# A change to a kernel

A Trainium2 kernel in raw Bass. Each change is traced through the code before it is run; then its result is given, and at the end why.

## The inputs

From the reference program:

~~~python
kernel_name = 'mk_flamingo_gated_d2_seqx_r8_63ba83'
~~~

The reference program's inputs, by name, type and shape:

~~~text
x: float32 [64, 64, 128]
ctx_1024: float32 [64, 64, 128]
g_xattn: float32 [2]
g_ffn: float32 [2]
L0_xattn_Wq: float32 [128, 128]
L0_xattn_bq: float32 [128]
L0_xattn_Wk: float32 [128, 128]
L0_xattn_bk: float32 [128]
L0_xattn_Wv: float32 [128, 128]
L0_xattn_bv: float32 [128]
L0_ffn_centroids: float32 [8, 128]
L0_ffn_ln_g: float32 [8, 128]
L0_ffn_ln_b: float32 [8, 128]
L0_ffn_w1: float32 [8, 512, 128]
L0_ffn_b1: float32 [8, 512]
L0_ffn_w2: float32 [8, 128, 512]
L0_ffn_b2: float32 [8, 128]
L1_xattn_Wq: float32 [128, 128]
L1_xattn_bq: float32 [128]
L1_xattn_Wk: float32 [128, 128]
L1_xattn_bk: float32 [128]
L1_xattn_Wv: float32 [128, 128]
L1_xattn_bv: float32 [128]
L1_ffn_wg_red: float32 [16, 128]
L1_ffn_wg: float32 [8, 16]
L1_ffn_w1: float32 [8, 128, 512]
L1_ffn_b1: float32 [8, 512]
L1_ffn_w2: float32 [8, 512, 128]
L1_ffn_b2: float32 [8, 128]
~~~

## The kernel

This version passes the check below. Parts that the changes do not touch are left out, as marked.

~~~python
from contextlib import ExitStack
import concourse.bass as bass
from concourse import mybir
F32 = mybir.dt.float32
BF16 = mybir.dt.bfloat16
I32 = mybir.dt.int32
ALU = mybir.AluOpType
ACT = mybir.ActivationFunctionType
X_AXIS = mybir.AxisListType.X
P = 128
EPS = 1e-5
GATE_EPS = 1e-4
EMPTY = 8192
WQ, WK, BQ, BK, GAINS, WV, WVT, BV, BVROW, GATE, EXTRA = 0, 128, 256, 257, 258, 262, 390, 518, 519, 647, 655
PACK = EXTRA + P
# ... lines 16 to 18 left out
def build(nc, t, out):
    B, S, D = t["x"].shape
    E = t["L0_ffn_centroids"].shape[0]
    F = t["W2_0"].shape[1] // E
    R = t["L1_ffn_wg_red"].shape[0]
    TOK = B * S
    TILES = TOK // P
    GT = 4
    G = TILES // GT
    W = GT * D
    SEQ = W // S
    FC = F // P
    ST = TILES + E - 1
    SW = F + FC + 2 + D
    KW = S + E
# ... lines 34 to 36 left out
    BATCHES = [(g * GT, (g + 1) * GT) for g in range(G)]
    NB = len(BATCHES)
# ... lines 39 to 44 left out
    assert NS + E // 2 == CHUNK - 1 and D == P and S * 2 == P and GT * TILES == P and ST % CHUNK == 0 and BATCHES[EARLY][1] - (E - 1) == CHUNK
# ... lines 46 to 49 left out
    with ExitStack() as ctx:
        def sb(name, shape, dt=F32):
            return ctx.enter_context(nc.sbuf_tensor(name, shape, dt))
        def sem(name):
            return ctx.enter_context(nc.semaphore(name))
        X = sb("X", [P, TILES, D + E])
        ROW = sb("ROW", [P, TILES, RW])
# ... lines 57 to 59 left out
        pack = [sb(f"pack{l}", [P, PACK]) for l in range(2)]
        tanh_g, half_g, neg_g = sb("tanh_g", [P, 4]), sb("half_g", [P, 1]), sb("neg_g", [P, 1])
        wsum, nb = sb("wsum", [P, 2]), sb("nb", [P, 2])
        wqp = [sb(f"wqp{l}", [P, D]) for l in range(2)]
        MT = [sb(f"MT{l}", [P, D]) for l in range(2)]
        kb = sb("kb", [P, 2])
        WvX = [sb(f"WvX{l}", [P, D + E]) for l in range(2)]
# ... lines 67 to 73 stand in the diff
        base = sb("base", [P, BMAX, E], BF16)
        iota_e = sb("iota_e", [P, E])
        to_full, to_count = sb("to_full", [P, E]), sb("to_count", [P, E])
        iota_s = sb("iota_s", [P, ST])
        minus_half = sb("minus_half", [P, 2, 3 * GT])
        inv_d = sb("inv_d", [P, 1])
# ... lines 80 to 82 left out
        K0 = [sb(f"K0{i}", [P, SEQ, KW]) for i in range(2)]
        V0 = [sb(f"V0{i}", [P, GT, VW]) for i in range(2)]
        K1 = sb("K1", [P, 2 * SEQ, KW])
        V1 = sb("V1", [P, TILES, VW])
        pr = [sb(f"pr{i}", [P, GT, S]) for i in range(2)]
# ... lines 88 to 120 left out
        bank = [ctx.enter_context(nc.psum_tensor(f"bank{i}", [P, 512], F32)) for i in range(6)]
        pO = ctx.enter_context(nc.psum_tensor("pO", [P, 2, 512], F32))
        pT, pS, pK, pV, pP = bank[0], bank[1], bank[2], bank[3:5], bank[5]
        pS3 = pS[:, 0:GT * KW].rearrange("p (j c) -> p j c", j=GT)
# ... lines 125 to 127 left out
        s_x = [sem(f"s_xin{g}") for g in range(G)]
        s_ctx = [sem(f"s_ctxin{g}") for g in range(G)]
        s_w2 = [sem(f"s_w2{l}") for l in range(2)]
        s_const, s_ident = sem("s_const"), sem("s_ident")
        s_dummy = sem("s_dummy")
        s_tanh, s_center, s_wqp, s_mt, s_mtc, s_gc, s_gcc, s_wvg, s_wvx, s_biasx, s_kgate = (
            sem(n) for n in ("s_tanh", "s_center", "s_wqp", "s_mt", "s_mtc", "s_gc", "s_gcc", "s_wvg", "s_wvx", "s_biasx", "s_kgate"))
        s_wsq, s_nsq, s_nmax, s_rn, s_gt = (sem(n) for n in ("s_wsq", "s_nsq", "s_nmax", "s_rn", "s_gt"))
# ... lines 136 to 155 left out
        def n(l, g):
            return l * G + g + 1
        def nb_(l, b):
            return l * NB + b + 1
# ... lines 160 to 175 left out
        def _(sp):
# ... lines 177 to 186 left out
            sp.dma_start(pack[1][:, :], t["pack1"]).then_inc(s_pack[1], 16)
            for g in range(2, G):
                load_x(0, g)
                load_ctx(g)
            for l in range(2):
                sp.dma_start(W2[l][:, :], t[f"W2_{l}"]).then_inc(s_w2[l], 16)
# ... lines 193 to 245 left out
            for g in range(G):
# ... lines 247 to 250 left out
        def _(pool):
            pool.memset(ident[:, :], 0.0).then_inc(s_ident, 1)
            pool.memset(minus_half[:, :, :], -0.5).then_inc(s_const, 1)
            pool.wait_ge(s_ident, 1)
            pool.affine_select(out=ident[:, :], in_=ident[:, :], compare_op=ALU.not_equal, fill=1.0, base=0,
                               pattern=[[-1, P]], channel_multiplier=1).then_inc(s_ident, 1)
            pool.memset(ones[:, :], 1.0).then_inc(s_const, 1)
            pool.memset(inv_d[:, :], 1.0 / D).then_inc(s_const, 1)
            pool.wait_ge(s_const, 3)
            def pow_a(l, g, count=1):
# ... lines 261 to 276 stand in the diff
                      allow_small_or_imprecise_dtypes=True).then_inc(s_const, 1)
            pool.iota(base[:, :, :], [[0, BMAX], [REGION, E]], base=0, channel_multiplier=0,
                      allow_small_or_imprecise_dtypes=True).then_inc(s_const, 1)
            pool.memset(oh[0][:, 0, :], 0.0).then_inc(s_const, 1)
            pool.memset(pad_rows[:, :], 0.0).then_inc(s_const, 1)
            pool.wait_ge(s_const, 13)
# ... lines 283 to 287 left out
            pool.iota(to_count[:, :], [[-REGION * P, E]], base=P - 1, channel_multiplier=0,
                      allow_small_or_imprecise_dtypes=True).then_inc(s_const, 1)
            pool.iota(iota_s[:, :], [[1, ST]], base=0, channel_multiplier=0,
                      allow_small_or_imprecise_dtypes=True).then_inc(s_const, 1)
            pool.memset(V1[:, :, VW - 1:VW], 1.0).then_inc(s_const, 1)
            pool.iota(to_full[:, :], [[-REGION * P, E]], base=0, channel_multiplier=0,
# ... lines 294 to 299 stand in the diff
                both = (2, 1)[l]
                pool.tensor_tensor(ROW[:, t0:t1, C0:C0 + both].rearrange("p t c -> p c t"), pinB[:, 0:both, t0:t1],
                                   minus_half[:, 0:both, 0:t1 - t0], ALU.pow).then_inc(s_powB, 1)
            def scatter_rows(l, first, end):
                for tt in range(first, end):
                    b = next(k for k, (_, t1) in enumerate(BATCHES) if tt < t1)
# ... lines 306 to 312 left out
            def attention(l):
                if l == 1:
                    pow_a(1, 0)
                    pow_a(1, 1)
                for i in range(G):
                    made = stats_in_step(l, i - 1)
                    if made and (l == 0 or i > 1):
                        pow_a(l, made[0], len(made))
                    if (l, i) == (1, 0):
                        pow_a(1, 2)
                        pow_a(1, 3, 2)
# ... lines 324 to 329 left out
            def tail(l):
                first = (G - 2) * GT
                scatter_rows(l, first, first + 2)
                pow_b(l, NB - 1)
# ... lines 334 to 346 left out
        def _(act):
            act.dma_start(pack[0][:, 0:WV], t["pack0"][:, 0:WV]).then_inc(s_pack[0], 16)
            act.dma_start(pack[0][:, WV:PACK], t["pack0"][:, WV:PACK]).then_inc(s_pack0b, 16)
            act.wait_ge(s_pack[0], 16)
            act.activation(tanh_g[:, :], pack[0][:, GAINS:GAINS + 4], ACT.Tanh).then_inc(s_tanh, 1)
            def prep_key(l):
                act.wait_ge(s_mt, l + 1)
                act.copy(MT[l][:, :], pP[:, 0:D])
                act.copy(kb[:, l:l + 1], pP[:, D:D + 1]).then_inc(s_mtc, 1)
            def prep_value(l):
                act.wait_ge(s_tanh, 1)
                if l == 0:
                    act.wait_ge(s_pack0b, 16)
                else:
                    act.wait_ge(s_pack[1], 16)
                act.activation(WvX[l][:, 0:D], pack[l][:, WVT:WVT + D], ACT.Copy, scale=tanh_g[:, l:l + 1]
                               ).then_inc(s_wvx, 1)
            def evict_k(l, g):
                act.wait_ge(s_K, n(l, g))
                if l == 0:
                    wait_group(act, s_S, 0, g - 2)
                    act.wait_ge(s_mtc, 1)
                    to = K0[g % 2][:, :, 0:S]
                else:
                    act.wait_ge(s_mtc, 2)
                    wait_group(act, s_S, 1, g - 2)
                    to = K1[:, (g % 2) * SEQ:(g % 2 + 1) * SEQ, 0:S]
                act.activation(to, pK[:, :].rearrange("p (q s) -> p q s", q=SEQ), ACT.Identity,
                               bias=kb[:, l:l + 1]).then_inc(s_kc, 1)
            def columns(l, b):
                t0, t1 = BATCHES[b]
                if l == 0:
                    act.wait_ge(s_powB, nb_(0, b))
                    act.activation(ROW[:, t0:t1, C2], ROW[:, t0:t1, R0], ACT.Identity, bias=ones[:, 0:1],
                                   scale=tanh_g[:, 2:3])
                    act.wait_ge(s_z, nb_(0, b))
                    act.activation(th[:, t0:t1], zz[:, t0:t1], ACT.Tanh, scale=0.5).then_inc(s_cact_th, 1)
                    act.wait_ge(s_cact_th, b + 1)
                    act.activation(ROW[:, t0:t1, C4], th[:, t0:t1], ACT.Identity, bias=half_g[:, 0:1],
                                   scale=half_g[:, 0:1]).then_inc(s_cact, 1)
# ... lines 387 to 389 left out
            def normalise(l, c):
                act.wait_ge(s_nm, n(l, c))
                wait_group(act, s_T, l, c - 2)
                for j in range(GT):
                    tt = c * GT + j
                    ins = act.activation(xn[c % 2][:, j, :], X[:, tt, 0:D], ACT.Identity,
                                         bias=nmA[:, tt:tt + 1], scale=rA[:, tt:tt + 1])
                ins.then_inc(s_xn, 1)
            def evict_queries(l, c):
                act.wait_ge(s_T, n(l, c))
                wait_group(act, s_S, l, c - 2)
                act.wait_ge(s_const, 3)
                act.activation(xnT[c % 2][:, :], pT[:, :], ACT.Identity, bias=inv_d[:, 0:1]).then_inc(s_xTc, 1)
            def attention(l):
# ... lines 404 to 414 stand in the diff
                    normalise(1, 0)
                    evict_queries(1, 0)
                    normalise(1, 1)
                for i in range(G):
                    act.wait_ge(s_max, n(l, i))
                    wait_group(act, s_PT, l, i - 2)
                    for j in range(GT):
# ... lines 422 to 431 stand in the diff
                        act.wait_ge(s_const, N_CONST)
                    pP3 = pP[0:S, :].rearrange("p (j c) -> p j c", j=GT)
                    for h in range(2):
                        part = slice(h * S, (h + 1) * S)
                        ins = act.copy(prT[i % 2][part, :, part], pP3[:, :, part])
                    ins.then_inc(s_pTc, 1)
                    if i + 1 < G:
# ... lines 439 to 449 stand in the diff
                    at = l * ST + s
                    act.wait_ge(s_h, at + 1)
                    if at >= 3:
                        act.wait_ge(s_y, at - 2)
                    for c in range(FC):
                        part = slice(c * P, (c + 1) * P)
                        ins = act.activation(hT[s % 3][:, part], pH[s % 3][:, part], func,
                                             bias=stage[s % NS][:, F + c:F + c + 1])
                    ins.then_inc(s_hTc, 1)
                    if l == 0:
# ... lines 460 to 463 left out
                        act.activation(x2b[s % 2][:, :], r[:, 0:D], ACT.Identity, bias=r[:, C3:C3 + 1],
                                       scale=r[:, C2:C2 + 1]).then_inc(s_x2, 1)
                    if (l, s) == (0, 3):
                        columns(0, NB - 1)
# ... lines 468 to 472 left out
        def _(dve):
            chain = [0]
            def mark(ins):
                chain[0] += 1
                ins.then_inc(s_dve, 1)
                return chain[0]
            def after(value):
                dve.wait_ge(s_dve, value)
            def link(ins):
                after(mark(ins))
            def prep_query(l):
                dve.wait_ge(s_pack[l], 16)
                wq = pack[l][:, WQ:WQ + D]
                link(dve.reduce_sum(wsum[:, l:l + 1], wq, X_AXIS))
                link(dve.scalar_tensor_tensor(nb[:, l:l + 1], wsum[:, l:l + 1], -1.0 / D, pack[l][:, BQ:BQ + 1],
                                              ALU.mult, ALU.add))
                dve.tensor_scalar(wqp[l][:, :], wq, nb[:, l:l + 1], D ** -0.5 if l == 0 else 1.0,
                                  ALU.add, ALU.mult).then_inc(s_wqp, 1)
            def prep_center():
                dve.wait_ge(s_ident, 2)
                dve.tensor_scalar(center[:, :], ident[:, :], -1.0 / D, None, ALU.add).then_inc(s_center, 1)
# ... lines 494 to 523 stand in the diff
                if l == 0:
                    wait_group(dve, s_PV, 0, g - 2)
                src = (pO[:, 0, :], pO[:, 1, :]) if l == 1 and g % 2 else pV
                for h in range(2):
                    to = V0[g % 2][:, 2 * h:2 * h + 2, 0:D + E] if l == 0 else V1[:, g * GT + 2 * h:g * GT + 2 * h + 2, 0:D + E]
                    ins = dve.tensor_tensor(to, src[h][:, 0:2 * (D + E)].rearrange("p (j c) -> p j c", j=2),
                                            biasx[l][:, :].unsqueeze(1).to_broadcast([P, 2, D + E]), ALU.add)
                ins.then_inc(s_vc, 1)
            def stats_a(l, g):
                dve.wait_ge(s_x[g], 16 * (l + 1))
                for tt in range(g * GT, (g + 1) * GT):
                    ins = dve.bn_stats(bnA[:, tt, :], X[:, tt, 0:D])
                link(ins)
                for tt in range(g * GT, (g + 1) * GT):
                    ins = dve.bn_aggr(mvA[:, tt, :], bnA[:, tt, :])
                link(ins)
                dve.tensor_scalar(pinA[:, tiles_of(g)], mvA[:, tiles_of(g), 1], EPS, None, ALU.add).then_inc(s_stA, 1)
            def shift_a(l, g):
                part = tiles_of(g)
                dve.wait_ge(s_powA, n(l, g))
                dve.scalar_tensor_tensor(nmA[:, part], mvA[:, part, 0], -1.0, rA[:, part], ALU.mult, ALU.mult
                                         ).then_inc(s_nm, 1)
            def route_pick(l, b, scored=None):
# ... lines 547 to 550 left out
                of_e = iota_e[:, :].unsqueeze(1).to_broadcast(te)
# ... lines 552 to 557 left out
                root = mark(dve.tensor_tensor(rAi[:, sl], pinA[:, sl], rA[:, sl], ALU.mult))
                if scored is not None:
                    ss = slice(*BATCHES[scored])
                    dve.wait_ge(s_cact, nb_(l, scored))
                    sums = mark(dve.reduce_sum(gsum[:, ss], ge[:, ss, :], X_AXIS))
# ... lines 563 to 565 left out
                done = mark(dve.tensor_tensor(lg[:, sl, :], xg[:, sl, :], rAi[:, sl].unsqueeze(2).to_broadcast(te), ALU.mult))
                if scored is not None:
                    after(sums)
                    sums = mark(dve.reciprocal(grec[:, ss], gsum[:, ss]))
                part_stats(t0 + 1)
                after(done)
                done = mark(dve.tensor_tensor(lg[:, sl, :], lg[:, sl, :], ROW[:, sl, OG:OG + E], ALU.add))
                part_stats(t0 + 2)
                after(done)
                done = mark(dve.reduce_max(top[:, sl], lg[:, sl, :], X_AXIS))
                if scored is not None:
                    after(sums)
                    dve.tensor_scalar(ROW[:, ss, C4], grec[:, ss], tanh_g[:, 3:4], None, ALU.mult).then_inc(s_cols, 1)
                stats = mark(part_stats(t0 + 3))
                after(done)
                done = mark(dve.tensor_tensor(hit[:, sl, :], lg[:, sl, :], top[:, sl].unsqueeze(2).to_broadcast(te), ALU.is_equal))
# ... lines 582 to 584 left out
                done = mark(dve.tensor_tensor(hit[:, sl, :], hit[:, sl, :], of_e, ALU.mult))
                whole_stats(t0 + 1)
                after(done)
                done = mark(dve.tensor_reduce(first[:, sl], hit[:, sl, :], X_AXIS, ALU.min))
                whole_stats(t0 + 2)
                stats = mark(whole_stats(t0 + 3))
                after(done)
                dve.tensor_tensor(oh[b][:, 1:, :], first[:, sl].unsqueeze(2).to_broadcast(te), of_e, ALU.is_equal
                                  ).then_inc(s_oh, 1)
                after(stats)
                if l == 0:
                    dve.tensor_scalar(pinB[:, 0, sl], ROW[:, sl, VAR], 1.0 + EPS, EPS * EPS, ALU.mult, ALU.add)
                dve.tensor_scalar(pinB[:, 1 - l, sl], ROW[:, sl, VAR], EPS, None, ALU.add).then_inc(s_pinB, 1)
                if b + 1 < NB:
                    dve.wait_ge(s_oh, nb_(l, b))
                    if l == 1:
                        dve.wait_ge(s_rank, nb_(0, NB - 1))
                    with nc.allow_low_precision(reason="counts up to TILES are exact in bfloat16"):
                        dve.reduce_sum(oh[b + 1][:, 0, :], oh[b][:, :, :].rearrange("p s e -> p e s"), X_AXIS
                                       ).then_inc(s_acc, 1)
            def route_slot(l, b):
# ... lines 606 to 608 left out
                if b == NB - 1:
                    dve.wait_ge(s_tot, 2 * l + 2)
                if b == EARLY:
                    dve.wait_ge(s_tot, 2 * l + 1)
                    dve.tensor_tensor(fcnt_i[:, :], pS[0:1, pT0:pT0 + E], to_full[0:1, :], ALU.add).then_inc(s_full, 1)
                pr3 = pS[:, pR0:pR0 + (t1 - t0) * E].rearrange("p (j e) -> p j e", e=E)
                link(dve.tensor_tensor(picked[:, sl, :], oh[b][:, 1:, :], pr3, ALU.mult))
                with nc.allow_low_precision(reason="one of the E terms is a whole number, the others are zero"):
                    dve.reduce_sum(slot[:, sl], picked[:, sl, :], X_AXIS).then_inc(s_slot, 1)
            def route_columns(l, b):
# ... lines 619 to 623 left out
                if l == 1:
                    ready = mark(dve.tensor_tensor(gd[:, sl, :], lg[:, sl, :], top[:, sl].unsqueeze(2).to_broadcast(te),
                                                   ALU.subtract))
                dve.wait_ge(s_powB, nb_(l, b))
                if l == 0:
                    dve.tensor_tensor(zz[:, sl], top[:, sl], ROW[:, sl, R0], ALU.mult).then_inc(s_z, 1)
                    dve.scalar_tensor_tensor(ROW[:, sl, C3], ROW[:, sl, C1], neg_g[:, :], ROW[:, sl, R0],
                                             ALU.mult, ALU.mult).then_inc(s_cols, 1)
                else:
                    after(ready)
                    dve.tensor_tensor(gd[:, sl, :], gd[:, sl, :], ROW[:, sl, C0:C0 + 1].to_broadcast(te), ALU.mult
                                      ).then_inc(s_z, 1)
            def route_score(l, b):
# ... lines 637 to 641 left out
                dve.tensor_scalar(ROW[:, sl, C4], grec[:, sl], tanh_g[:, 3:4], None, ALU.mult).then_inc(s_cols, 1)
            def residual(l, i):
                part = tiles_of(i)
                dve.wait_ge(s_PV, n(l, i))
                pO4 = pO[:, :, 0:2 * VW].rearrange("p b (j c) -> p b j c", j=2)
# ... lines 647 to 650 left out
                for j in range(GT):
                    tt = i * GT + j
                    ins = dve.scalar_tensor_tensor(ROW[:, tt, 0:D + E], pO4[:, j // 2, j % 2, 0:D + E], rden[:, tt:tt + 1],
                                                   X[:, tt, :], ALU.mult, ALU.add)
                ins.then_inc(s_x1, 1)
            def early_table(l):
# ... lines 657 to 659 left out
                ready = mark(dve.tensor_tensor_scan(fend[:, :], ones[0:1, 0:E], full[:, :], 0.0, ALU.mult, ALU.add))
                dve.tensor_scalar(fskip[:, :], full[:, :], -1.0, float(REGION), ALU.mult, ALU.add)
                after(ready)
                te = [1, CHUNK, E]
                link(dve.tensor_tensor(fpast[:, :, :], iota_s[0:1, 0:CHUNK].unsqueeze(2).to_broadcast(te),
                                       fend[:, :].unsqueeze(1).to_broadcast(te), ALU.is_ge))
                dve.reduce_sum(eid_f[:, 0:CHUNK], fpast[:, :, :], X_AXIS)
                link(dve.tensor_tensor(fjump[:, :, :], fpast[:, :, :], fskip[:, :].unsqueeze(1).to_broadcast(te), ALU.mult))
# ... lines 668 to 671 left out
            def early_taken(l):
# ... lines 673 to 675 left out
                mark(dve.tensor_scalar(iota_l[:, :], iota_s[0:1, 0:LATER], taken[:, 0:1], None, ALU.add))
            def later_counts(l):
                dve.wait_ge(s_tot, 2 * l + 2)
                tot = pS[0:1, pT0:pT0 + E]
# ... lines 680 to 683 left out
                dve.tensor_tensor_scan(tend[:, :], ones[0:1, 0:E], tcnt[:, :], 0.0, ALU.mult, ALU.add)
                link(dve.tensor_tensor(skip[:, :], shift_e[:, :], tcnt[:, :], ALU.subtract))
            def later_table(l):
                te = [1, LATER, E]
                part = slice(CHUNK, ST)
                link(dve.tensor_tensor(past[:, :, :], iota_s[0:1, 0:LATER].unsqueeze(2).to_broadcast(te),
                                       tend[:, :].unsqueeze(1).to_broadcast(te), ALU.is_ge))
                dve.reduce_sum(eid_f[:, part], past[:, :, :], X_AXIS)
                link(dve.tensor_tensor(jump[:, :, :], past[:, :, :], skip[:, :].unsqueeze(1).to_broadcast(te), ALU.mult))
                dve.tensor_scalar(eid[:, part], eid_f[:, part], float(E - 1), None, ALU.min)
                link(dve.reduce_sum(blk_f[:, part], jump[:, :, :], X_AXIS))
# ... lines 695 to 713 stand in the diff
                else:
                    for i in range(4):
                        dve.wait_ge(s_sc[i], 16 * BATCHES[EARLY][1] // 4)
                        dve.wait_ge(s_scl[i], 16 * (TILES - BATCHES[EARLY][1]) // 4)
                    for g in range(G - 3):
                        evict_v(1, g)
                    stats_a(1, 0)
                    evict_v(1, G - 3)
                    shift_a(1, 0)
                    stats_a(1, 1)
                    evict_v(1, G - 2)
                    evict_v(1, G - 1)
                    shift_a(1, 1)
                for i in range(G):
                    dve.wait_ge(s_S, n(l, i))
                    dve.reduce_max(nmx[:, tiles_of(i)], pS3[:, :, 0:S], X_AXIS, negate=True).then_inc(s_max, 1)
                    b = batch_after(i - 1)
# ... lines 731 to 738 stand in the diff
                        route_slot(l, b)
                        if b == EARLY + 1:
                            early_table(l)
# ... lines 742 to 750 stand in the diff
            def make_hat(l, s):
                at = l * ST + s
                r = rows[s % NR]
                dve.wait_ge(s_row[s % NR], 16 * uses(l, s, NR))
                if at >= 3:
                    dve.wait_ge(s_rt, at - 2)
                dve.tensor_scalar(hat[s % 3][:, :], r[:, 0:D], r[:, C1:C1 + 1], r[:, C0:C0 + 1],
                                  ALU.subtract, ALU.mult).then_inc(s_hat, 1)
            def mlp(l):
                def make_rT(s):
                    at = l * ST + s
                    dve.wait_ge(s_rt, at + 1)
                    if at >= 3:
                        dve.wait_ge(s_h, at - 2)
                    px = pX[s % 2][:, 0:P]
                    if l == 0:
                        stg = stage[s % NS]
                        dve.wait_ge(s_stage[s % NS], 16 * uses(0, s, NS))
                        dve.tensor_scalar(rT[s % 3][:, :], px, stg[:, F + FC:F + FC + 1],
                                          stg[:, F + FC + 1:F + FC + 2], ALU.mult, ALU.add).then_inc(s_rtc, 1)
                    else:
                        dve.tensor_copy(rT[s % 3][:, :], px).then_inc(s_rtc, 1)
                def make_out(s):
                    at = l * ST + s
# ... lines 775 to 778 left out
                    dve.wait_ge(s_y, at + 1)
                    dve.tensor_tensor(yb[s % 2][:, :], pO[:, s % 2, 0:D], stage[s % NS][:, F + FC + 2:SW], ALU.add
                                      ).then_inc(s_yb, 1)
                    if at >= NO:
                        dve.wait_ge(s_done[s % NO], 16 * (uses(l, s, NO) - 1))
                    dve.wait_ge(s_yb, at + 1)
                    if l == 0:
                        dve.wait_ge(s_x2, s + 1)
                    dve.scalar_tensor_tensor(ob[s % NO][:, :], yb[s % 2][:, :], r[:, C4:C4 + 1], residue,
                                             ALU.mult, ALU.add).then_inc(s_out, 1)
                route_pick(l, NB - 1, NB - 2 if l == 1 else None)
                route_slot(l, NB - 1)
                for i in range(-4, ST + 1):
# ... lines 792 to 797 left out
                    if i == -4:
                        route_columns(l, NB - 1)
# ... lines 800 to 803 left out
                    if i == 1 and l == 1:
                        route_score(1, NB - 1)
# ... lines 806 to 810 left out
        def _(pe):
            def prep_mt(l):
                pe.wait_ge(s_wqp, l + 1)
                if l == 1:
                    pe.wait_ge(s_mtc, 1)
                pe.matmul(pP[:, 0:D], pack[l][:, WK:WK + D], wqp[l][:, :], start=True, stop=True)
                pe.matmul(pP[:, D:D + 1], wqp[l][:, :], pack[l][:, BK:BK + 1], start=True, stop=True).then_inc(s_mt, 1)
            def prep_gate(l):
                if l == 0:
                    pe.wait_ge(s_center, 1)
                    pe.wait_ge(s_pack0b, 16)
# ... lines 822 to 832 stand in the diff
                pe.matmul(pO[:, 1, 0:E], ones[0:R, :], wsq[0:R, :], start=True, stop=True)
                pe.matmul(pO[:, 1, E:2 * E], pack[1][0:R, EXTRA:EXTRA + D], pack[1][0:R, GATE:GATE + E],
                          start=True, stop=True).then_inc(s_nsq, 1)
            def project_k(l, g):
                if l == 0:
                    pe.wait_ge(s_ctx[g], 16)
# ... lines 839 to 841 left out
            def project_v(l, g):
                to = (pO[:, 0, :], pO[:, 1, :]) if l == 1 and g % 2 else pV
                if l == 1 and g == 1:
                    pe.wait_ge(s_yb, ST)
                pe.wait_ge(s_wvx, l + 1)
                pe.wait_ge(s_biasx, l + 1)
                wait_group(pe, s_vc, l, g - 1 - l)
                vw = D + E
                for h in range(2):
                    for j in range(2):
                        at = g * W + (2 * h + j) * P
                        ins = pe.matmul(to[h][:, j * vw:(j + 1) * vw], ctxT[:, at:at + P], WvX[l][:, :],
                                        start=True, stop=True)
                ins.then_inc(s_V, 1)
            def turn_queries(l, g):
                pe.wait_ge(s_xn, n(l, g))
                wait_group(pe, s_xTc, l, g - 1)
                for j in range(GT):
                    ins = pe.transpose(pT[:, j * P:(j + 1) * P], xn[g % 2][:, j, :], ident[:, :])
                ins.then_inc(s_T, 1)
            def scores(l, g):
                pe.wait_ge(s_xTc, n(l, g))
                if l == 0:
                    pe.wait_ge(s_kc, g + 1)
                    pe.wait_ge(s_kgate, 1)
                    pe.wait_ge(s_gcc, 1)
                else:
                    pe.wait_ge(s_kc, n(1, g))
                    pe.wait_ge(s_kgate, 2)
                wait_group(pe, s_exp, l, g - 1)
                done = [b for b, (_, t1) in enumerate(BATCHES) if t1 <= (g - 1) * GT]
                if done or l == 1:
                    pe.wait_ge(s_slot, nb_(l, done[-1]) if done else NB)
                if l == 1 and g == 0:
                    pe.wait_ge(s_eid, 2)
                    pe.wait_ge(s_vc, 2 * G)
                for j in range(GT):
                    for h in range(2):
                        at = j * P + h * S
                        q = 2 * j + h
                        keys = K0[g % 2][:, q, :] if l == 0 else K1[:, (g % 2) * SEQ + q, :]
                        ins = pe.matmul(pS[h * S:(h + 1) * S, j * KW:(j + 1) * KW], xnT[g % 2][:, at:at + S], keys,
                                        start=True, stop=True)
                ins.then_inc(s_S, 1)
            def turn_probs(l, g):
# ... lines 887 to 889 left out
                    pe.wait_ge(s_mtc, 2)
                for j in range(GT):
                    ins = pe.transpose(pP[0:S, j * P:(j + 1) * P], pr[g % 2][:, j, :], ident[:, :])
                ins.then_inc(s_PT, 1)
            def weigh_values(l, g):
                pe.wait_ge(s_pTc, n(l, g))
# ... lines 896 to 903 stand in the diff
                                    start=True, stop=True)
                ins.then_inc(s_PV, 1)
            def ranks(l, b):
                t0, t1 = BATCHES[b]
                k = t1 - t0
                pe.wait_ge(s_oh, nb_(l, b))
                wait_group(pe, s_exp, l, min(t1 // GT, G - 1))
                if l * (NB - 1) + b >= 1:
                    pe.wait_ge(s_acc, l * (NB - 1) + b)
                if l == 0 and b == 0:
                    pe.wait_ge(s_const, N_CONST)
                def region(first, count):
                    return pS[:, pR0 + first * E:pR0 + (first + count) * E]
                def slots(first, count):
                    return oh[b][:, first:first + count, :].rearrange("p s e -> p (s e)")
                pe.matmul(region(0, k), before[:, :], slots(1, k), start=True, stop=False)
                pe.matmul(region(0, k), ones_b[:, :], base[:, 0:k, :].rearrange("p s e -> p (s e)"), start=False, stop=False)
                for shift in range(1, k + 1):
                    ins = pe.matmul(region(shift - 1, k + 1 - shift), ones_b[:, :], slots(0, k + 1 - shift),
                                    start=False, stop=shift == k)
                ins.then_inc(s_rank, 1)
                if b in (EARLY, NB - 1):
                    tot = pS[:, pT0:pT0 + E]
                    pe.matmul(tot, ones_b[:, :], base[:, 0, :], start=True, stop=False)
                    for s in range(k + 1):
                        ins = pe.matmul(tot, ones_b[:, :], oh[b][:, s, :], start=False, stop=s == k)
                    ins.then_inc(s_tot, 1)
# ... lines 931 to 942 left out
            def attention(l):
                if l == 0:
                    pe.wait_ge(s_ident, 2)
                    for k in range(10):
                        pe.matmul(pO[:, 0, 0:P], ident[:, :], ident[:, :], start=True, stop=True)
                    pe.wait_ge(s_pack[0], 16)
                    prep_mt(0)
# ... lines 950 to 959 stand in the diff
                        if g == G - 3:
                            project_k(1, 0)
                        if g == G - 2:
                            fill_time(3)
                    fill_time(3)
# ... lines 965 to 992 stand in the diff
                    if at >= 2:
                        pe.wait_ge(s_rtc, at - 1)
                    pe.transpose(pX[s % 2][:, 0:P], hat[s % 3][:, :], ident[:, :]).then_inc(s_rt, 1)
                def first_product(s):
                    at = l * ST + s
                    pe.wait_ge(s_rtc, at + 1)
# ... lines 999 to 1004 stand in the diff
                    ins.then_inc(s_h, 1)
                def second_product(s):
                    at = l * ST + s
                    if s == 0:
                        wait_group(pe, s_x1, l, G - 1)
                    pe.wait_ge(s_hTc, at + 1)
                    if at >= 2:
                        pe.wait_ge(s_yb, at - 1)
                    for c in range(FC):
                        ins = pe.matmul(pO[:, s % 2, 0:D], hT[s % 3][:, c * P:(c + 1) * P],
                                        W2[l][:, bass.ds(experts[l][s] * F + c * P, P)], start=c == 0, stop=c == FC - 1)
                    ins.then_inc(s_y, 1)
# ... lines 1017 to 1035 left out
def _laid_out(inputs):
# ... lines 1037 to 1041 left out
    for l in range(2):
        pack = _np.zeros((P, PACK), _np.float32)
        for at, m in ((WQ, "q"), (WK, "k"), (WV, "v")):
            pack[:, at:at + d] = a[f"L{l}_xattn_W{m}"]
        pack[:, WVT:WVT + d] = a[f"L{l}_xattn_Wv"].T
        for at, m in ((BQ, "q"), (BK, "k"), (BV, "v")):
            pack[:, at] = a[f"L{l}_xattn_b{m}"]
        pack[:, GAINS:GAINS + 4] = _np.concatenate([a["g_xattn"], a["g_ffn"]])[None, :]
        pack[:, BVROW:BVROW + d] = a[f"L{l}_xattn_bv"][None, :]
        if l == 0:
            pack[:, GATE:GATE + a["L0_ffn_centroids"].shape[0]] = a["L0_ffn_centroids"].T
        else:
            e, r = a["L1_ffn_wg"].shape
            pack[0:r, GATE:GATE + e] = a["L1_ffn_wg"].T
            pack[0:r, EXTRA:EXTRA + d] = a["L1_ffn_wg_red"]
        laid[f"pack{l}"] = pack
# ... lines 1058 to 1082 left out
~~~

## The check

Each version is built for the chip and then run in the instruction-level simulator with its race detector on. The run must end, and the outputs must be finite and agree with the reference within bounds. A version can fail by a data race, a semaphore race, a deadlock, NaN or inf, wrong values, a read of memory that it has not written, or a refusal by the build. The simulator fills memory that was never written with NaN and refuses most reads of bytes that still belong to an earlier tile. The race detector takes semaphore waits and drains, with what follows from them, as order. Queue order serves between TensorE's matmuls and transposes, except in the row-tile case below; on another engine it does not order a compute instruction's write after an earlier compute instruction's read, whatever the distance. It also counts as data races, when nothing orders them, two engines on one PSUM bank and 32-partition quadrant, reads included; two matmuls from different row tiles of one tiling mode into one bank and quadrant; and two Pool instructions in which different Q7 cores both read or both write the same 16 partitions, the cores being counted from each operand's start partition. A wait on an engine's compute instruction covers its earlier compute instructions. Most reads of SBUF or PSUM bytes last written under another tensor's name are refused, padding included.

## Change 1, to the kernel above

~~~diff
--- before.py
+++ after.py
@@ -67,7 +67,7 @@
         biasx = [sb(f"biasx{l}", [P, D + E]) for l in range(2)]
         center = sb("center", [P, P])
         gc = [sb(f"gc{l}", [P, E]) for l in range(2)]
-        wsq, nsq, rn, gt = sb("wsq", [P, E]), sb("nsq", [P, E]), sb("rn", [P, E]), sb("gt", [P, E])
+        wsq, nsq, rn, gt, wgr = (sb(name, [P, E]) for name in ("wsq", "nsq", "rn", "gt", "wgr"))
         ident = sb("ident", [P, P])
         before, ones_b = sb("before", [P, P], BF16), sb("ones_b", [P, P], BF16)
         ones = sb("ones", [P, P])
@@ -261,16 +261,11 @@
                 pool.wait_ge(s_stA, n(l, g + count - 1))
                 part = slice(g * GT, (g + count) * GT)
                 pool.tensor_tensor(rA[:, part], pinA[:, part], minus_half[:, 0, 0:count * GT], ALU.pow).then_inc(s_powA, count)
-            pow_a(0, 0)
             pool.memset(X[:, :, D:D + E], 0.0).then_inc(s_xz, 1)
-            pow_a(0, 1)
             pool.memset(prT[0][:, :, :], 0.0).then_inc(s_const, 1)
             for i in range(2):
                 pool.memset(V0[i][:, :, VW - 1:VW], 1.0).then_inc(s_const, 1)
-            pool.wait_ge(s_nmax, 1)
-            pool.tensor_tensor(rn[:, :], nsq[:, :], minus_half[:, 0, 0:E], ALU.pow).then_inc(s_rn, 1)
             pool.memset(prT[1][:, :, :], 0.0).then_inc(s_const, 1)
-            pow_a(0, 2)
             pool.memset(before[:, :], 1.0).then_inc(s_const, 1)
             pool.memset(ones_b[:, :], 1.0).then_inc(s_const, 1)
             pool.iota(iota_e[:, :], [[1, E]], base=-E, channel_multiplier=0,
@@ -294,6 +289,10 @@
                       allow_small_or_imprecise_dtypes=True).then_inc(s_const, 1)
             pool.memset(taken_end[:, 0:1], 0.0).then_inc(s_const, 1)
             pool.memset(taken_end[:, E + 1:E + 2], float(CHUNK)).then_inc(s_const, 1)
+            for g in range(3):
+                pow_a(0, g)
+            pool.wait_ge(s_nmax, 1)
+            pool.tensor_tensor(rn[:, :], nsq[:, :], minus_half[:, 0, 0:E], ALU.pow).then_inc(s_rn, 1)
             def pow_b(l, b):
                 t0, t1 = BATCHES[b]
                 pool.wait_ge(s_pinB, nb_(l, b))
@@ -404,11 +403,9 @@
                 if l == 0:
                     prep_key(0)
                     normalise(0, 0)
+                    evict_k(0, 0)
                     prep_value(0)
-                    evict_k(0, 0)
                     evict_queries(0, 0)
-                    prep_key(1)
-                    act.activation(half_g[:, :], tanh_g[:, 2:3], ACT.Copy, scale=0.5)
                     normalise(0, 1)
                 else:
                     evict_k(1, 0)
@@ -422,10 +419,10 @@
                         tt = i * GT + j
                         act.activation(pr[i % 2][:, j, :], pS3[:, j, 0:S], ACT.Exp, bias=nmx[:, tt:tt + 1])
                     act.copy(xg[:, tiles_of(i), :], pS3[:, :, S:KW]).then_inc(s_exp, 1)
+                    if (l, i) == (0, 0):
+                        prep_key(1)
                     if i + 1 < G:
                         evict_k(l, i + 1)
-                    if (l, i) == (0, 0):
-                        prep_value(1)
                     act.wait_ge(s_PT, n(l, i))
                     wait_group(act, s_PV, l, i - 2)
                     if l == 0 and i < 2:
@@ -439,11 +436,26 @@
                         evict_queries(l, i + 1)
                     if i + 2 < G:
                         normalise(l, i + 2)
+                    if (l, i) == (0, 0):
+                        act.activation(half_g[:, :], tanh_g[:, 2:3], ACT.Copy, scale=0.5)
                     b = batch_after(i - 1)
                     if b is not None:
                         columns(l, b)
+            def next_gate():
+                tg = tanh_g[:, 1:2]
+                prep_value(1)
+                act.activation(biasx[1][:, 0:D], pack[1][:, BVROW:BVROW + D], ACT.Copy, scale=tg)
+                act.wait_ge(s_gc, 2)
+                act.copy(gc[1][:, :], pV[1][:, 16:16 + E]).then_inc(s_gcc, 1)
+                act.wait_ge(s_gcc, 2)
+                act.copy(K1[:, :, S:KW], gc[1][:, :].unsqueeze(1).to_broadcast([P, 2 * SEQ, E])).then_inc(s_kgate, 1)
+                act.wait_ge(s_wvg, 2)
+                act.activation(WvX[1][:, D:D + E], pV[1][:, 0:E], ACT.Copy, scale=tg)
+                act.activation(biasx[1][:, D:D + E], pV[1][:, 32:32 + E], ACT.Copy, scale=tg).then_inc(s_biasx, 1)
             def mlp(l):
                 func = ACT.Relu if l == 0 else ACT.Gelu
+                if l == 0:
+                    next_gate()
                 if l == 1:
                     columns(1, NB - 1)
                 for s in range(ST):
@@ -494,30 +506,28 @@
             def gate_norm():
                 dve.tensor_tensor(wsq[0:R, :], pack[1][0:R, GATE:GATE + E], pack[1][0:R, GATE:GATE + E], ALU.mult
                                   ).then_inc(s_wsq, 1)
+            def gate_floor():
                 dve.wait_ge(s_nsq, 1)
+                dve.tensor_copy(wgr[:, :], pO[:, 1, E:2 * E])
                 dve.tensor_scalar(nsq[:, :], pO[:, 1, 0:E], GATE_EPS ** 2, None, ALU.max).then_inc(s_nmax, 1)
             def gate_scale():
                 dve.wait_ge(s_rn, 1)
-                dve.tensor_tensor(gt[:, :], pO[:, 1, E:2 * E], rn[:, :], ALU.mult).then_inc(s_gt, 1)
-            def gate_columns(l):
-                dve.wait_ge(s_gc, l + 1)
-                dve.tensor_copy(gc[l][:, :], pS[:, 0:E] if l == 0 else pO[:, 1, 16:16 + E]).then_inc(s_gcc, 1)
-                dve.wait_ge(s_gcc, l + 1)
-                if l == 0:
-                    for i in range(2):
-                        ins = dve.tensor_copy(K0[i][:, :, S:KW], gc[0][:, :].unsqueeze(1).to_broadcast([P, SEQ, E]))
-                else:
-                    ins = dve.tensor_copy(K1[:, :, S:KW], gc[1][:, :].unsqueeze(1).to_broadcast([P, 2 * SEQ, E]))
+                dve.tensor_tensor(gt[:, :], wgr[:, :], rn[:, :], ALU.mult).then_inc(s_gt, 1)
+            def gate_columns():
+                dve.wait_ge(s_gc, 1)
+                dve.tensor_copy(gc[0][:, :], pS[:, 0:E]).then_inc(s_gcc, 1)
+                dve.wait_ge(s_gcc, 1)
+                for i in range(2):
+                    ins = dve.tensor_copy(K0[i][:, :, S:KW], gc[0][:, :].unsqueeze(1).to_broadcast([P, SEQ, E]))
                 ins.then_inc(s_kgate, 1)
-            def value_bias(l):
+            def value_bias():
                 dve.wait_ge(s_tanh, 1)
-                dve.wait_ge(s_wvg, l + 1)
-                tg = tanh_g[:, l:l + 1]
-                if l == 0:
-                    mark(dve.tensor_scalar(neg_g[:, :], tanh_g[:, 2:3], -1.0, None, ALU.mult))
-                dve.tensor_scalar(WvX[l][:, D:D + E], pO[:, l, 0:E], tg, None, ALU.mult)
-                dve.tensor_scalar(biasx[l][:, 0:D], pack[l][:, BVROW:BVROW + D], tg, None, ALU.mult)
-                dve.tensor_scalar(biasx[l][:, D:D + E], pO[:, l, 32:32 + E], tg, None, ALU.mult).then_inc(s_biasx, 1)
+                dve.wait_ge(s_wvg, 1)
+                tg = tanh_g[:, 0:1]
+                mark(dve.tensor_scalar(neg_g[:, :], tanh_g[:, 2:3], -1.0, None, ALU.mult))
+                dve.tensor_scalar(WvX[0][:, D:D + E], pO[:, 0, 0:E], tg, None, ALU.mult)
+                dve.tensor_scalar(biasx[0][:, 0:D], pack[0][:, BVROW:BVROW + D], tg, None, ALU.mult)
+                dve.tensor_scalar(biasx[0][:, D:D + E], pO[:, 0, 32:32 + E], tg, None, ALU.mult).then_inc(s_biasx, 1)
             def evict_v(l, g):
                 dve.wait_ge(s_V, n(l, g))
                 dve.wait_ge(s_biasx, l + 1)
@@ -695,19 +705,17 @@
                 link(dve.tensor_tensor(blk_f[:, part], blk_f[:, part], iota_l[:, :], ALU.add))
                 dve.tensor_scalar(blk[:, part], blk_f[:, part], float(DUMMY), None, ALU.min).then_inc(s_eid, 1)
             def first_groups():
+                prep_query(0)
                 prep_center()
                 stats_a(0, 0)
-                prep_query(0)
+                gate_columns()
                 shift_a(0, 0)
                 stats_a(0, 1)
-                gate_columns(0)
-                value_bias(0)
+                value_bias()
                 shift_a(0, 1)
-                evict_v(0, 0)
                 prep_query(1)
                 gate_norm()
-                stats_a(0, 2)
-                gate_scale()
+                evict_v(0, 0)
             def attention(l):
                 if l == 0:
                     first_groups()
@@ -731,8 +739,10 @@
                     if b is not None:
                         route_pick(l, b, b - 1 if l == 1 and b >= 1 else None)
                     if (l, i) == (0, 0):
-                        gate_columns(1)
-                        value_bias(1)
+                        gate_floor()
+                        stats_a(0, 2)
+                        stats_a(0, 3)
+                        shift_a(0, 2)
                     if l == 0 and i + 1 < G:
                         evict_v(0, i + 1)
                     if b is not None:
@@ -742,9 +752,12 @@
                         if b == EARLY + 2:
                             early_taken(l)
                     for g in stats_in_step(l, i):
-                        stats_a(l, g)
-                    if i + 2 < G:
+                        if (l, g) != (0, 3):
+                            stats_a(l, g)
+                    if i + 2 < G and (l, i) != (0, 0):
                         shift_a(l, i + 2)
+                    if (l, i) == (0, 1):
+                        gate_scale()
                     if b is not None:
                         route_columns(l, b)
                     residual(l, i)
@@ -822,11 +835,12 @@
                     pe.matmul(pS[:, 0:E], center[:, :], pack[0][:, GATE:GATE + E], start=True, stop=True).then_inc(s_gc, 1)
                 else:
                     pe.wait_ge(s_gt, 1)
-                    pe.matmul(pO[:, 1, 16:16 + E], center[:, :], gt[:, :], start=True, stop=True).then_inc(s_gc, 1)
+                    pe.matmul(pV[1][:, 16:16 + E], center[:, :], gt[:, :], start=True, stop=True).then_inc(s_gc, 1)
             def prep_value(l):
+                to = pO[:, 0, :] if l == 0 else pV[1]
                 pe.wait_ge(s_gcc, l + 1)
-                pe.matmul(pO[:, l, 0:E], pack[l][:, WV:WV + D], gc[l][:, :], start=True, stop=True)
-                pe.matmul(pO[:, l, 32:32 + E], pack[l][:, BV:BV + 1].to_broadcast([P, P]), gc[l][:, :],
+                pe.matmul(to[:, 0:E], pack[l][:, WV:WV + D], gc[l][:, :], start=True, stop=True)
+                pe.matmul(to[:, 32:32 + E], pack[l][:, BV:BV + 1].to_broadcast([P, P]), gc[l][:, :],
                           start=True, stop=True).then_inc(s_wvg, 1)
             def gate_norm():
                 pe.wait_ge(s_wsq, 1)
@@ -896,8 +910,8 @@
                 pe.wait_ge(s_vc, g + 1 if l == 0 else 2 * G)
                 wait_group(pe, s_x1, l, g - 1)
                 if (l, g) == (0, 0):
-                    pe.wait_ge(s_wvx, 2)
-                    pe.wait_ge(s_biasx, 2)
+                    pe.wait_ge(s_biasx, 1)
+                    pe.wait_ge(s_nmax, 1)
                 for j in range(GT):
                     v = V0[g % 2][:, j, :] if l == 0 else V1[:, g * GT + j, :]
                     ins = pe.matmul(pO[:, j // 2, (j % 2) * VW:(j % 2 + 1) * VW], prT[g % 2][:, j, :], v,
@@ -950,10 +964,8 @@
                     prep_gate(0)
                     project_k(0, 0)
                     prep_value(0)
+                    turn_queries(0, 0)
                     project_v(0, 0)
-                    turn_queries(0, 0)
-                    prep_mt(1)
-                    gate_norm()
                 else:
                     for g in range(G):
                         project_v(1, g)
@@ -965,28 +977,34 @@
                     turn_queries(1, 0)
                 for i in range(G):
                     scores(l, i)
+                    if (l, i) == (0, 0):
+                        gate_norm()
+                        prep_mt(1)
                     if i + 1 < G:
                         project_k(l, i + 1)
-                    if l == 0 and i + 1 < G:
+                    if l == 0 and 1 <= i < G - 1:
                         project_v(0, i + 1)
-                    if (l, i) == (0, 0):
-                        prep_gate(1)
-                        prep_value(1)
-                    elif i >= 1:
+                    if i >= 1:
                         keep_warm(1, l, i - 1)
                     turn_probs(l, i)
                     if i + 1 < G:
                         turn_queries(l, i + 1)
+                    if (l, i) == (0, 0):
+                        project_v(0, 1)
                     b = batch_after(i - 1)
                     if b is not None:
                         ranks(l, b)
                     weigh_values(l, i)
             def mlp(l):
                 load_experts(l, 0, CHUNK)
-                ranks(l, NB - 1)
-                pe.wait_ge(s_w2[l], 16)
                 pe.wait_ge(s_kc, n(l, G - 1))
                 pe.wait_ge(s_vc, n(l, G - 1))
+                if l == 0:
+                    prep_gate(1)
+                ranks(l, NB - 1)
+                if l == 0:
+                    prep_value(1)
+                pe.wait_ge(s_w2[l], 16)
                 def turn_rows(s):
                     at = l * ST + s
                     pe.wait_ge(s_hat, at + 1)
@@ -999,6 +1017,8 @@
                     pe.wait_ge(s_stage[s % NS], 16 * uses(l, s, NS))
                     if at >= 3:
                         pe.wait_ge(s_hTc, at - 2)
+                    if at == 2:
+                        pe.wait_ge(s_biasx, 2)
                     for c in range(FC):
                         part = slice(c * P, (c + 1) * P)
                         ins = pe.matmul(pH[s % 3][:, part], stage[s % NS][:, part], rT[s % 3][:, :], start=True, stop=True)
~~~

### Trace

1. Hunks in order.
 - SBUF: `wgr` [P,E] is new.
 - Pool: `pow_a(0,0..2)` and the `rn` pow move behind all the constants.
 - ACT attention: `evict_k(0,0)` goes before `prep_value(0)`, `prep_key(1)` after exp(0,0), `half_g` after normalise(0,2), and `prep_value(1)` leaves the loop.
 - ACT mlp(0): `next_gate` is new and takes over layer 1's gc, K1 gate columns, WvX and biasx, reading pV[1] (bank[4]).
 - DVE: `gate_norm` is split, `gate_floor` copies pO to `wgr`, and the gate and bias functions now serve layer 0 only. `first_groups` is reordered, and step (0,0) takes stats 2 and 3.
 - PE: `prep_gate(1)` and `prep_value(1)` move to mlp(0) and bank[4]. `gate_norm` and `prep_mt(1)` follow scores(0,0). Waits change in weigh_values(0,0), and first_product gains a wait.

2. Sizes. GT=4 and `GT * TILES == P` give TILES=32 and G=8; D=128, S=64. `wgr` adds E floats per partition, which is small.

3. Pool constants. Does the move upset `wait_ge(s_const, 13)`? Before it come minus_half, ones, inv_d (3), prT[0] (4), two V0 (6), prT[1] (7), before (8), ones_b (9), iota_e (10), base (11), oh (12), pad_rows (13). That is exactly 13, all Pool increments, and the moved instructions increment other semaphores. The printed lines there wait only on Pool's own semaphores (283 to 287 are left out). Pool operands all start at partition 0, so the Q7 split is the same for each.

4. Start-up, by hand, looking for a cycle.
 - DVE: prep_query(0) → s_wqp 1; prep_center → s_center 1; stats_a(0,0) → s_stA 1; gate_columns waits s_gc 1.
 - PE: the warm matmuls, prep_mt(0) (s_wqp 1), prep_gate(0) (s_center 1) → s_gc 1. gate_columns then gives s_gcc 1 and s_kgate 1.
 - Pool: pow_a(0,0) → s_powA 1; DVE shift_a → s_nm 1.
 - ACT: prep_key(0) needs s_mt 1, normalise(0,0) needs s_nm 1, evict_k(0,0) needs s_K 1 from project_k(0,0), which PE issues before turn_queries(0,0). Then prep_value(0) gives s_wvx 1, and evict_queries needs s_T 1.
 - PE: prep_value(0) on s_gcc 1 → s_wvg 1; turn_queries(0,0) on s_xn 1; project_v(0,0) on s_wvx 1 and s_biasx 1.
 - DVE: value_bias takes s_wvg 1, stats_a(0,1) and shift_a(0,1) take s_powA 2 from Pool, prep_query(1) and gate_norm give s_wqp 2 and s_wsq, then evict_v(0,0) takes s_V 1. No cycle: each wait leads to an earlier instruction in its producer's stream.

5. Step (0,0). PE after scores(0,0): `gate_norm` waits s_wsq, set in first_groups. It reads `ones`; scores had waited s_xTc 1, and ACT had waited `s_const, 3` before that, so Pool's write is ordered. prep_mt(1) waits s_wqp 2 and s_mtc 1, so pP is already evacuated. Next project_k(0,1), turn_probs(0,0), turn_queries(0,1), project_v(0,1).
 ACT: exp(0,0), prep_key(1) on s_mt 2, evict_k(0,1) on s_K 2, then s_PT 1. The printed `pe.wait_ge(s_mtc, 2)` stands in turn_probs, its condition left out; prep_key(1) does not wait for turn_probs, so it can be met.
 DVE: reduce_max, gate_floor on s_nsq 1, stats 2, stats 3, shift_a(0,2) on s_powA 3. Pool's order is pow_a(0,2), then rn, so pow_a(0,2) waits only for stats 2. evict_v(0,1) takes s_V 2, whose PE predecessors need, among others, s_max 1 (through s_exp 1) and s_xn 2. residual takes s_PV 1. It all moves.

6. Do the removed waits in weigh_values(0,0) expose pO? It writes both pO banks. Readers: value_bias on bank 0, closed by `pe.wait_ge(s_biasx, 1)`; gate_floor on bank 1, closed by `pe.wait_ge(s_nmax, 1)`. The `wgr` copy is issued before the instruction that increments s_nmax, and the wait covers it. Layer 1's gate no longer uses pO. project_v and evict_v for layer 0 use pV.

7. Groups 3 and onward. The stats loop skips (0,3), already done, so s_stA counts 4 in order. shift_a(0,2) is skipped by `(l, i) != (0, 0)`, already done. shift_a(0,3) at i=1 needs s_powA 4 from Pool's `pow_a(l, made[0], len(made))`. `stats_in_step` is left out; stats 3 is now no later than it was in any listing of it.

8. `gate_scale` at (0,1). wgr is written and read by DVE: is the read-after-write ordered? s_nmax → Pool's rn → s_rn → DVE wait, so yes. nsq goes the same way. Both inputs are SBUF at partition 0, legal. s_gt 1 feeds prep_gate(1).

9. half_g. It is written late in step (0,0) on ACT and read in `columns`, behind `act.wait_ge(s_cact_th, b + 1)`, a later ACT instruction's semaphore, which covers it. Its input tanh_g was waited for in prep_value(0) through s_tanh.

10. mlp(0), the bank[4] protocol. PE waits s_kc 8 and s_vc 8, so DVE has finished reading pV. prep_gate(1) waits s_gt 1, writes columns 16:16+E, s_gc 2. ACT prep_value(1) waits s_pack[1], then s_gc 2, copies gc[1], s_gcc 2. PE writes bank[4] again only in prep_value(1) after `s_gcc, l + 1` = 2, and ACT reads again only after s_wvg 2. Between those the two engines alternate.
 Who reuses bank[4] next? pH and pX are defined in left-out lines. They need five banks while ranks uses pS (bank[1]), so bank[4] is among them. The new `if at == 2: pe.wait_ge(s_biasx, 2)` guards the first write to pH[2]. Whether pH[2] is bank[4] is not printed; nothing printed contradicts it.

11. Deadlock there? PE's ranks(0,7) waits s_oh 8 from DVE's route_pick(0,7), whose printed lines need no ACT work from mlp(0). Then prep_value(1) waits s_gcc 2, which ACT gives from s_gc 2, already issued before ranks. ACT then waits s_wvg 2, and afterwards s_h 1. At at==2 the s_biasx 2 wait depends on nothing later. No cycle.

12. Mixed incrementers: s_gcc, s_kgate and s_biasx now take 1 from DVE and 2 from ACT. Can ACT's increment meet a wait for 1? ACT's come behind s_gc 2, or in its queue after that, and s_gc 2 follows PE's scores(0,0), which waited s_gcc 1 and s_kgate 1, and project_v(0,0), which waited s_biasx 1. PE's waits for 1 were passed, and DVE's own waits for 1 precede evictions that s_vc 8 reports. Ordered. s_wvx stays on ACT alone.

13. ACT legality. PSUM reads with `scale=tg` and ACT.Copy match the existing prep_value form; the broadcast gc[1] source is a free-dimension zero step. K1's S:KW columns are written whole: 2*SEQ by E. The gc[1] read is behind s_gcc 2. Layer 1 scores wait s_kgate 2; project_v(1) waits s_wvx 2 and s_biasx 2, whose increment follows the WvX gate write. evict_v(1) waits s_biasx 2. All bytes are written before use.

14. Weighing. No fault found. The riskiest new access is ACT's reading of bank[4] during early mlp(0), closed by `pe.wait_ge(s_biasx, 2)` at at==2, provided the unprinted pH layout puts bank[4] at index 2. A bank conflict there would be the likeliest failure; the forecast is a pass.

Verdict before the run: it passes the check (chance of passing: 80 in 100).

### Result

The version passed the check.

## Why change 1 passed

A near version failed with a data race:

~~~text
RaceCondition: Single-core race (core 0)
READ(pack1) without proper synchronization with prior op WRITE(pack1) that updates s_pack1 to 16, but this READ only waited on s_pack1 >= 0. The prior op is SDMA packets on HWDGE queue of SP (qSPDynamicHW) engines 0,1,2,3,4,5,6,7,8,9,10,11,12,13,14,15 (#4 on engine 0).
Prior Instruction I-56 :  SP DMACopy out=[dt.float32@pack1_set:[[783, 128], [1, 783]]] in=[dt.float32@in_pack1_dram_set:[[783, 128], [1, 783]]] queue=qSPDynamicHW mode=Copy oob_is_err=True cce_op=AluOpType.bypass single_packet=False ant_dge_precooked=True  update:S[s_pack1]+=16
[cut]
~~~

From that version to this one:

~~~diff
--- before.py
+++ after.py
@@ -714,6 +714,6 @@
                 value_bias()
                 shift_a(0, 1)
+                prep_query(1)
                 gate_norm()
-                prep_query(1)
                 evict_v(0, 0)
             def attention(l):
~~~

The easiest place to break is the reordered `first_groups`. The Vector `gate_norm` reads `pack[1][0:R, GATE:GATE + E]` twice as SBUF input and has no wait of its own. Its order after SP's load of pack1 comes from the call just before it: `prep_query(1)` opens with `dve.wait_ge(s_pack[l], 16)`, with l = 1. The Vector queue passes that wait before it reaches `gate_norm`, and 16 is the full DMA count. The Trainium skill's page on DMA says that only the full count means the data has landed.

The near version calls `gate_norm()` before `prep_query(1)`. Its message says a READ of pack1 "only waited on s_pack1 >= 0" against the SP DMACopy I-56. The reader is cut from the message, but the swap is the only difference. It leaves two reads of pack1 with no such wait before them: the Vector `gate_norm`'s `tensor_tensor`, and the Tensor `gate_norm`, which waits only for `s_wsq` from it. Both lack the same wait.

Later readers are covered. Tensor `gate_norm` waits `s_wsq`, `prep_mt(1)` waits `s_wqp` 2, and Scalar's `prep_value(1)` waits `s_pack[1]` itself before `next_gate` reads `BVROW`. The passing kernel before the change had the same order of the two calls. The rule applied is the check's: waits make order. On a chip the near version could read pack1 before it landed (not run).

The trace in hindsight. The forecast was right, but no step tested the order that the near run shows to be decisive. Step 4 only passes over it: "prep_query(1) and gate_norm give s_wqp 2 and s_wsq" names the order without asking who waits for pack1. Step 10 does so for Scalar's `prep_value(1)` alone.

Step 6 is false in "Layer 1's gate no longer uses pO": Tensor `gate_norm` still writes `pO[:, 1, 0:E]` and `pO[:, 1, E:2 * E]`, and `gate_floor` reads both. Only the `center` product and `prep_value(1)` moved to `pV[1]`. Step 4 is wrong in a detail: `stats_a(0, 1)` does not take `s_powA` 2, for which only `shift_a(0, 1)` waits, and it comes before `value_bias`, not after.

Steps 5, 7 and 10 rested on left-out lines: the condition in `turn_probs`, `stats_in_step`, and the banks of pH and pX. The pass settles those doubts for the simulator only.

To carry over. When calls in a start-up sequence are reordered, find for each call that reads a DMA-loaded buffer the wait that covers it, and check that a wait borrowed from a neighbouring call on the same engine still comes first.
